# A change to a kernel

A Trainium2 kernel in Tile for eight cores. Each change is traced through the code before it is run; then its result is given, and at the end why.

## The inputs

From the reference program:

~~~python
kernel_name = 'mk_seq_postln_d1_jaxref_r8_1ad984'
~~~

The reference program's inputs, by name, type and shape, before any split over the cores:

~~~text
L0_attn_x: bfloat16 [8, 512, 256]
L0_attn_Wq: bfloat16 [256, 256]
L0_attn_Wk: bfloat16 [64, 256]
L0_attn_Wv: bfloat16 [64, 256]
L0_attn_Wo: bfloat16 [256, 256]
L0_ffn_w_gate: bfloat16 [256, 1024]
L0_ffn_w_up: bfloat16 [256, 1024]
L0_ffn_w_down: bfloat16 [1024, 256]
~~~

## The kernel

This version passes the check below.

~~~python
import numpy as np
import ml_dtypes
import concourse.bass as bass
import concourse.tile as tile
from concourse import mybir
BF = mybir.dt.bfloat16
F32 = mybir.dt.float32
A = mybir.AluOpType
F = mybir.ActivationFunctionType
SCALE = 8.0 ** -0.5
EPS = 1e-5
S, D, H, G = 512, 256, 32, 8
SETS = [(0, 0), (0, 1), (0, 2), (1, 0), (1, 1), (1, 2), (2, 0), (2, 1)]
BLOCKS = [(0, 128), (128, 128), (256, 128), (384, 128)]
def input_shard_spec():
    return {"L0_attn_x": (("core_a", "core_b", "hbm"), None, None)}
def _consts():
    ident = np.eye(128, dtype=np.float32)
    pq = np.zeros((128, 256), np.float32)
    for i in range(3):
        for r in range(4):
            for d in range(8):
                rho, col = 32 * i + 8 * r + d, 32 * r + 8 * i + d
                pq[rho, col] = 1.0
                e, sgn = (d - 4, 1.0) if d >= 4 else (d + 4, -1.0)
                pq[32 * i + 8 * r + e, 128 + col] = sgn
    pkv = np.zeros((128, 192), np.float32)
    for g in range(G):
        for d in range(8):
            c = 8 * g + d
            pkv[c, c] = 1.0
            e, sgn = (d - 4, 1.0) if d >= 4 else (d + 4, -1.0)
            pkv[8 * g + e, 64 + c] = sgn
            pkv[64 + c, 128 + c] = 1.0
    sel = np.zeros((128, 8, 128), np.float32)
    ones = np.zeros((128, 24), np.float32)
    par_of = (np.arange(128) // 32) % 2
    ones[:, 16] = par_of == 0
    ones[:, 17] = par_of == 1
    for s, (t, i) in enumerate(SETS):
        for r in range(4):
            for d in range(8):
                sel[8 * s + d, s, 32 * r + 8 * i + d] = 1.0
            ones[32 * r + 24 + i, 2 * s + r % 2] = 1.0
            ones[32 * r + 27 + i, 2 * s + r % 2] = 1.0
    inv = 1.0 / 10000.0 ** (np.arange(0, 8, 2, dtype=np.float32) / 8)
    fr = np.einsum("i,j->ij", np.arange(S, dtype=np.float32), inv.astype(np.float32))
    emb = np.concatenate([fr, fr], -1)
    cos = np.tile(np.cos(emb).T, (16, 1))
    sin = np.tile(np.sin(emb).T, (16, 1))
    parts = [ident, pq, pkv, ones, cos, sin, sel.reshape(128, 1024)]
    return [p.astype(np.float32) for p in parts]
def kernel(tc, ins, outs):
    nc = tc.nc
    out = outs[0]
    x = ins["L0_attn_x"]
    ident, pq, pkv, ones, cos, sin, sel = _consts()
    bf = ml_dtypes.bfloat16
    c_early = nc.inline_tensor(np.concatenate([ident, pq, pkv, ones], 1).astype(bf), name="c_early")
    c_trig = nc.inline_tensor(np.concatenate([cos, sin], 1).astype(bf), name="c_trig")
    c_sel = nc.inline_tensor(sel[:64].astype(bf), name="c_sel")
    NE = 128 + 256 + 192 + 24
    import contextlib
    with contextlib.ExitStack() as es:
        cp = es.enter_context(tc.tile_pool(name="const", bufs=1))
        wp = es.enter_context(tc.tile_pool(name="work", bufs=2))
        pp = es.enter_context(tc.tile_pool(name="probs", bufs=4))
        ce = cp.tile([128, NE], BF, name="ce")
        trig = cp.tile([128, 2, S], BF, name="trig")
        selt = cp.tile([64, 8, 128], BF, name="selt")
        xs = cp.tile([128, 4, D], BF, name="xs")
        wq = cp.tile([96, 3, D], BF, name="wq")
        wkv = cp.tile([128, D], BF, name="wkv")
        wo = cp.tile([128, 2, D], BF, name="wo")
        wg = cp.tile([128, 2, 1024], BF, name="wg")
        wu = cp.tile([128, 2, 1024], BF, name="wu")
        wd = cp.tile([128, 2, 4, D], BF, name="wd")
        nc.sync.dma_start(out=xs[:], in_=x[0, :, :].rearrange("(t p) d -> p t d", p=128))
        nc.scalar.dma_start(out=ce[:], in_=c_early[:, :])
        nc.gpsimd.dma_start(out=wkv[:64, :], in_=ins["L0_attn_Wk"][:, :])
        nc.gpsimd.dma_start(out=wkv[64:, :], in_=ins["L0_attn_Wv"][:, :])
        nc.sync.dma_start(out=wq[:, 0:2, :], in_=ins["L0_attn_Wq"][0:192, :].rearrange("(t p) d -> p t d", p=96))
        nc.sync.dma_start(out=wq[:64, 2, :], in_=ins["L0_attn_Wq"][192:256, :])
        nc.scalar.dma_start(out=trig[:], in_=c_trig[:, :].rearrange("p (a s) -> p a s", a=2))
        nc.gpsimd.dma_start(out=selt[:], in_=c_sel[:, :].rearrange("p (a s) -> p a s", a=8))
        nc.sync.dma_start(out=wo[:], in_=ins["L0_attn_Wo"][:, :].rearrange("(t p) d -> p t d", p=128))
        nc.sync.dma_start(out=wg[:], in_=ins["L0_ffn_w_gate"][:, :].rearrange("(t p) i -> p t i", p=128))
        nc.sync.dma_start(out=wu[:], in_=ins["L0_ffn_w_up"][:, :].rearrange("(t p) i -> p t i", p=128))
        nc.sync.dma_start(out=wd[:], in_=ins["L0_ffn_w_down"][:, :].rearrange("(h j r) n -> j h r n", h=2, r=4))
        idt = ce[:, 0:128]
        pqt = ce[:, 128:384]
        pkvt = ce[:, 384:576]
        onesf = cp.tile([128, 24], F32, name="onesf")
        nc.vector.tensor_copy(onesf[:], ce[:, 576:600])
        mhalf = cp.tile([128, 1], F32, name="mhalf")
        nc.gpsimd.memset(mhalf[:], -0.5)
        xT = cp.tile([128, 2, S], BF, name="xT")
        wqT = cp.tile([128, 2, 3, 256], BF, name="wqT")
        wkvT = cp.tile([128, 2, 192], BF, name="wkvT")
        woT = cp.tile([128, 2, D], BF, name="woT")
        QT = cp.tile([128, 3, S], BF, name="QT")
        KR = cp.tile([64, S], BF, name="KR")
        KF = cp.tile([128, 8, S], BF, name="KF")
        KP = [[cp.tile([128, S], BF, name="KP%d_%d" % (i, j)) for j in range(2)] for i in range(8)]
        V = cp.tile([128, 4, G, 9], BF, name="V")
        nc.gpsimd.memset(V[:, :, :, 8:9], 1.0)
        with tc.tile_pool(name="ps0", bufs=4, space=bass.MemoryType.PSUM) as ps0:
            for kt in range(2):
                pt = ps0.tile([128, S], BF, name="pt", tag="ps")
                for tt in range(4):
                    nc.tensor.transpose(pt[:, tt * 128:(tt + 1) * 128], xs[:, tt, kt * 128:(kt + 1) * 128], idt)
                if kt == 0:
                    nc.vector.tensor_copy(xT[:, kt, :], pt[:])
                else:
                    nc.scalar.copy(xT[:, kt, :], pt[:])
            for kt in range(2):
                pw = ps0.tile([128, 192], F32, name="pw", tag="ps")
                nc.tensor.matmul(pw[:], wkv[:, kt * 128:(kt + 1) * 128], pkvt, start=True, stop=True)
                nc.vector.tensor_copy(wkvT[:, kt, :], pw[:])
            for t in range(3):
                n = 96 if t < 2 else 64
                pw = ps0.tile([128, 2, 256], F32, name="pwq", tag="ps")
                for kt in range(2):
                    nc.tensor.matmul(pw[:, kt, :], wq[:n, t, kt * 128:(kt + 1) * 128], pqt[:n, :], start=True, stop=True)
                nc.scalar.copy(wqT[:, :, t, :], pw[:])
            def rope(dst, np_, lhs_a, lhs_r):
                pa = ps0.tile([128, S], F32, name="pa", tag="ps")
                pr = ps0.tile([128, S], F32, name="pr", tag="ps")
                for kt in range(2):
                    nc.tensor.matmul(pa[:np_, :], lhs_a(kt), xT[:, kt, :], start=kt == 0, stop=kt == 1)
                for kt in range(2):
                    nc.tensor.matmul(pr[:np_, :], lhs_r(kt), xT[:, kt, :], start=kt == 0, stop=kt == 1)
                ta = wp.tile([128, S], F32, name="ta")
                tb = wp.tile([128, S], F32, name="tb")
                nc.vector.tensor_tensor(ta[:np_, :], pa[:np_, :], trig[:np_, 0, :], op=A.mult)
                nc.vector.tensor_tensor(tb[:np_, :], pr[:np_, :], trig[:np_, 1, :], op=A.mult)
                nc.vector.tensor_tensor(dst, ta[:np_, :], tb[:np_, :], op=A.add)
            rope(KR[:, :], 64, lambda kt: wkvT[:, kt, 0:64], lambda kt: wkvT[:, kt, 64:128])
            def build_kp(s):
                pk = ps0.tile([128, S], F32, name="pk", tag="ps")
                nc.tensor.matmul(pk[:], selt[:, s, :], KR[:], start=True, stop=True)
                nc.scalar.copy(KF[:, s, :], pk[:])
                for par in range(2):
                    eng = nc.vector if s == 0 else nc.gpsimd
                    eng.tensor_scalar(KP[s][par][:], KF[:, s, :], onesf[:, 16 + par:17 + par], onesf[:, 2 * s + par:2 * s + par + 1], op0=A.mult, op1=A.add)
            for t in range(3):
                rope(QT[:, t, :], 128, lambda kt: wqT[:, kt, t, 0:128], lambda kt: wqT[:, kt, t, 128:256])
                if t == 0:
                    build_kp(0)
                    build_kp(1)
                    build_kp(2)
                    for kt in range(4):
                        pv = ps0.tile([128, 64], F32, name="pv", tag="ps")
                        for k2 in range(2):
                            nc.tensor.matmul(pv[:], xT[:, k2, kt * 128:(kt + 1) * 128], wkvT[:, k2, 128:192], start=k2 == 0, stop=k2 == 1)
                        nc.vector.tensor_copy(V[:, kt, :, 0:8], pv[:].rearrange("p (g d) -> p g d", g=G))
            for s in range(3, 8):
                build_kp(s)
            for kt in range(2):
                pt = ps0.tile([128, D], BF, name="pto", tag="ps")
                for ot in range(2):
                    nc.tensor.transpose(pt[:, ot * 128:(ot + 1) * 128], wo[:, ot, kt * 128:(kt + 1) * 128], idt)
                nc.vector.tensor_copy(woT[:, kt, :], pt[:])
        psS = es.enter_context(tc.tile_pool(name="psS", bufs=2, space=bass.MemoryType.PSUM))
        psM = es.enter_context(tc.tile_pool(name="psM", bufs=2, space=bass.MemoryType.PSUM))
        psF = es.enter_context(tc.tile_pool(name="psF", bufs=1, space=bass.MemoryType.PSUM))
        def scores_exp(b0, bn, heads):
            nh = len(heads)
            sc = psS.tile([128, 1024], F32, name="sc")
            scv = sc[:].rearrange("p (h k q) -> p h k q", h=nh, k=4)
            half = nh // 2
            for kt in range(4):
                for j in range(half):
                    for jj in (j, j + half):
                        s, r = divmod(heads[jj], 4)
                        p = 64 * (r // 2)
                        nc.tensor.matmul(scv[:, jj, kt, :], KP[s][r % 2][p:p + 64, kt * 128:(kt + 1) * 128],
                                         QT[p:p + 64, SETS[s][0], b0:b0 + bn], start=True, stop=True)
            pr = pp.tile([128, 1024], BF, name="pr")
            nc.scalar.activation(pr[:], sc[:], F.Exp, scale=SCALE)
            return pr[:].rearrange("p (h k q) -> p h k q", h=nh, k=4)
        def av(o, pr, heads, bn):
            for j, h in enumerate(heads):
                for kt in range(4):
                    nc.tensor.matmul(o[:bn, h, :], pr[:, j, kt, :], V[:, kt, h // 4, :], start=kt == 0, stop=kt == 3)
        def layernorm(dst, y, bn):
            st = wp.tile([128, 6], F32, name="st")
            mv = wp.tile([128, 2], F32, name="mv")
            ve = wp.tile([128, 1], F32, name="ve")
            rs = wp.tile([128, 1], F32, name="rs")
            nc.vector.bn_stats(st[:bn, :], y)
            nc.vector.bn_aggr(mv[:bn, :], st[:bn, :])
            nc.vector.tensor_scalar(ve[:bn, :], mv[:bn, 1:2], EPS, None, op0=A.add)
            nc.gpsimd.tensor_tensor(rs[:bn, :], ve[:bn, :], mhalf[:bn, :], op=A.pow)
            nc.vector.tensor_scalar(dst, y, mv[:bn, 0:1], rs[:bn, :], op0=A.subtract, op1=A.mult)
        def post(bi, o):
            b0, bn = BLOCKS[bi]
            last = bi == len(BLOCKS) - 1
            def gap(n=1):
                if not last:
                    for _ in range(n):
                        yield
            rd = wp.tile([128, H], F32, name="rd")
            on = wp.tile([128, H, 8], BF, name="on")
            nc.vector.reciprocal(rd[:bn, :], o[:bn, :, 8])
            nc.vector.tensor_tensor(on[:bn], o[:bn, :, 0:8], rd[:bn, :].unsqueeze(2).to_broadcast([bn, H, 8]), op=A.mult)
            yield from gap(2)
            onf = on[:].rearrange("p h d -> p (h d)")
            pt = psM.tile([128, 2, 128], BF, name="pt2", tag="om")
            for kt in range(2):
                nc.tensor.transpose(pt[:, kt, :bn], onf[:bn, kt * 128:(kt + 1) * 128], idt[:bn, :bn])
            oT = wp.tile([128, 2, 128], BF, name="oT")
            nc.vector.tensor_copy(oT[:, :, :bn], pt[:, :, :bn])
            yield from gap()
            pw = psM.tile([128, D], F32, name="pwo", tag="om")
            for kt in range(2):
                nc.tensor.matmul(pw[:bn, :], oT[:, kt, :bn], woT[:, kt, :], start=kt == 0, stop=kt == 1)
            y = wp.tile([128, D], F32, name="y")
            tt, p0 = divmod(b0, 128)
            nc.vector.tensor_tensor(y[:bn, :], pw[:bn, :], xs[p0:p0 + bn, tt, :], op=A.add)
            x1 = wp.tile([128, D], BF, name="x1", bufs=3)
            layernorm(x1[:bn, :], y[:bn, :], bn)
            yield from gap(3)
            pt = psM.tile([128, 2, 128], BF, name="pt3", tag="om")
            for kt in range(2):
                nc.tensor.transpose(pt[:, kt, :bn], x1[:bn, kt * 128:(kt + 1) * 128], idt[:bn, :bn])
            x1T = wp.tile([128, 2, 128], BF, name="x1T")
            nc.vector.tensor_copy(x1T[:, :, :bn], pt[:, :, :bn])
            yield from gap()
            hs = []
            def up_half(pool_tile, w, hf, r0):
                for r in (r0, r0 + 1):
                    for kt in range(2):
                        nc.tensor.matmul(pool_tile[:, r, :bn], w[:, kt, bass.ds(hf * 512 + r, 128, step=4)], x1T[:, kt, :bn], start=kt == 0, stop=kt == 1)
            for hf in range(2):
                pg = psF.tile([128, 4, 128], F32, name="pg", tag="g")
                up_half(pg, wg, hf, 0)
                yield from gap()
                up_half(pg, wg, hf, 2)
                yield from gap()
                th = wp.tile([128, 4, 128], F32, name="th")
                nc.scalar.activation(th[:, :, :bn], pg[:, :, :bn], F.Tanh, scale=0.5)
                pu = psF.tile([128, 4, 128], F32, name="pu", tag="u")
                up_half(pu, wu, hf, 0)
                yield from gap()
                up_half(pu, wu, hf, 2)
                g1 = wp.tile([128, 4, 128], F32, name="g1")
                h = wp.tile([128, 4, 128], F32, name="h")
                nc.vector.scalar_tensor_tensor(g1[:, :, :bn], th[:, :, :bn], 1.0, pg[:, :, :bn], op0=A.add, op1=A.mult)
                nc.vector.tensor_tensor(h[:, :, :bn], g1[:, :, :bn], pu[:, :, :bn], op=A.mult)
                yield from gap()
                a = wp.tile([128, 4, 128], F32, name="a")
                nc.vector.tensor_scalar(a[:, :, :bn].bitcast(mybir.dt.int32), h[:, :, :bn].bitcast(mybir.dt.int32), 0x7FFFFFFF, None, op0=A.bitwise_and)
                mx = wp.tile([128, 2, 128], F32, name="mx")
                mn = wp.tile([128, 2, 128], F32, name="mn")
                av_ = a[:].rearrange("p (u v) q -> p u v q", v=2)
                nc.vector.tensor_tensor(mx[:, :, :bn], av_[:, :, 0, :bn], av_[:, :, 1, :bn], op=A.max)
                nc.vector.tensor_tensor(mn[:, :, :bn], av_[:, :, 0, :bn], av_[:, :, 1, :bn], op=A.min)
                lo = wp.tile([128, 128], F32, name="lo")
                hi = wp.tile([128, 128], F32, name="hi")
                th2 = wp.tile([128, 128], F32, name="th2")
                nc.vector.tensor_tensor(lo[:, :bn], mx[:, 0, :bn], mx[:, 1, :bn], op=A.min)
                nc.vector.tensor_tensor(hi[:, :bn], mn[:, 0, :bn], mn[:, 1, :bn], op=A.max)
                nc.vector.tensor_tensor(th2[:, :bn], lo[:, :bn], hi[:, :bn], op=A.max)
                mk = wp.tile([128, 4, 128], BF, name="mk")
                nc.vector.tensor_tensor(mk[:, :, :bn], a[:, :, :bn], th2[:, :bn].unsqueeze(1).to_broadcast([128, 4, bn]), op=A.is_ge)
                hh = wp.tile([128, 4, 128], BF, name="hh", tag="hh", bufs=3)
                nc.gpsimd.tensor_tensor(hh[:, :, :bn], mk[:, :, :bn], h[:, :, :bn], op=A.mult)
                hs.append(hh)
            yield from gap(4)
            pd = psF.tile([128, D], F32, name="pd", tag="g")
            for hf in range(2):
                for r in range(4):
                    nc.tensor.matmul(pd[:bn, :], hs[hf][:, r, :bn], wd[:, hf, r, :], start=hf == 0 and r == 0, stop=hf == 1 and r == 3)
                    if r % 2:
                        yield from gap()
            y2 = wp.tile([128, D], F32, name="y2")
            nc.vector.scalar_tensor_tensor(y2[:bn, :], pd[:bn, :], 0.5, x1[:bn, :], op0=A.mult, op1=A.add)
            ob = wp.tile([128, D], BF, name="ob", tag="ob%d" % bi, bufs=1)
            every = cp.tile([128, 8, D], BF, name="every%d" % bi)
            layernorm(ob[:bn, :], y2[:bn, :], bn)
            with tc.collective(replica_groups=[list(range(8))], shared_outs=[every[:]], sems=1) as cc:
                (recv,) = cc.sems
                cc.remote_dma_broadcast_einops(every[:], ob[:], remote_sem=recv, repeat="R p f -> S p R f")
                cc.wait_inc(recv, 16, acquire=[every[:]])
            nc.sync.dma_start(out=out[:, b0:b0 + bn, :].rearrange("r p f -> p r f"), in_=every[:bn])
            yield
        chunks = []
        for bi, (b0, bn) in enumerate(BLOCKS):
            if bn == 128:
                hl = [[4 * s + par, 4 * s + par + 2] for s in range(8) for par in range(2)]
            else:
                hl = [[4 * s + r for r in range(4)] for s in range(8)]
            for heads in hl:
                chunks.append((bi, b0, bn, heads, heads is hl[-1]))
        LAG = 2
        os_, prs = {}, {}
        active = []
        def advance():
            for g in list(active):
                if next(g, "end") == "end":
                    active.remove(g)
        def do_av(c):
            bi, b0, bn, heads, last = chunks[c]
            if bi not in os_:
                os_[bi] = psM.tile([128, H, 9], F32, name="o", tag="om")
            av(os_[bi], prs.pop(c), heads, bn)
            if last:
                active.append(post(bi, os_[bi]))
        with tc.manual_schedule(engines={mybir.EngineType.PE, mybir.EngineType.Activation, mybir.EngineType.DVE, mybir.EngineType.Pool}):
            for c, (bi, b0, bn, heads, last) in enumerate(chunks):
                prs[c] = scores_exp(b0, bn, heads)
                if c >= LAG:
                    do_av(c - LAG)
                advance()
            for c in range(len(chunks) - LAG, len(chunks)):
                do_av(c)
            while active:
                advance()
~~~

## The check

Each version is built for the chip and then run in the instruction-level simulator with its race detector on. The run must end, and the outputs must be finite and agree with the reference within bounds. A version can fail by a data race, a semaphore race, a deadlock, NaN or inf, wrong values, a read of memory that it has not written, or a refusal by the build. The simulator fills memory that was never written with NaN and refuses most reads of bytes that still belong to an earlier tile. Tile gives a tile its slot at its first write; tiles of one tag take their slots in the order in which the code first writes them, while other ready work may be reordered; a deadlock over slots is found when the kernel is built.

## Change 1, to the kernel above

~~~diff
--- before.py
+++ after.py
@@ -41,6 +41,7 @@
         for r in range(4):
             for d in range(8):
                 sel[8 * s + d, s, 32 * r + 8 * i + d] = 1.0
+                sel[64 + 8 * s + d, s, 32 * r + 8 * i + d] = 1.0
             ones[32 * r + 24 + i, 2 * s + r % 2] = 1.0
             ones[32 * r + 27 + i, 2 * s + r % 2] = 1.0
     inv = 1.0 / 10000.0 ** (np.arange(0, 8, 2, dtype=np.float32) / 8)
@@ -48,26 +49,36 @@
     emb = np.concatenate([fr, fr], -1)
     cos = np.tile(np.cos(emb).T, (16, 1))
     sin = np.tile(np.sin(emb).T, (16, 1))
-    parts = [ident, pq, pkv, ones, cos, sin, sel.reshape(128, 1024)]
-    return [p.astype(np.float32) for p in parts]
+    kcs = np.concatenate([cos[:64], sin[64:]], 0)
+    return ident, pq, pkv, ones, cos, sin, kcs, sel
 def kernel(tc, ins, outs):
     nc = tc.nc
     out = outs[0]
     x = ins["L0_attn_x"]
-    ident, pq, pkv, ones, cos, sin, sel = _consts()
+    ident, pq, pkv, ones, cos, sin, kcs, sel = _consts()
     bf = ml_dtypes.bfloat16
-    c_early = nc.inline_tensor(np.concatenate([ident, pq, pkv, ones], 1).astype(bf), name="c_early")
-    c_trig = nc.inline_tensor(np.concatenate([cos, sin], 1).astype(bf), name="c_trig")
-    c_sel = nc.inline_tensor(sel[:64].astype(bf), name="c_sel")
-    NE = 128 + 256 + 192 + 24
+    cat = lambda *ps: np.ascontiguousarray(np.concatenate(ps, 1))
+    c_a = nc.inline_tensor(cat(ident, pkv).astype(bf), name="c_a")
+    c_b = nc.inline_tensor(cat(kcs).astype(bf), name="c_b")
+    c_c = nc.inline_tensor(cat(pq, cos[:, :128], sin[:, :128], sel[:, 0, :]).astype(bf), name="c_c")
+    c_d = nc.inline_tensor(cat(cos[:, 128:], sin[:, 128:]).astype(bf), name="c_d")
+    c_e = nc.inline_tensor(np.ascontiguousarray(sel[:, 1:].reshape(128, 896)).astype(bf), name="c_e")
+    c_f = nc.inline_tensor(np.ascontiguousarray(ones), name="c_f")
     import contextlib
     with contextlib.ExitStack() as es:
         cp = es.enter_context(tc.tile_pool(name="const", bufs=1))
         wp = es.enter_context(tc.tile_pool(name="work", bufs=2))
         pp = es.enter_context(tc.tile_pool(name="probs", bufs=4))
-        ce = cp.tile([128, NE], BF, name="ce")
-        trig = cp.tile([128, 2, S], BF, name="trig")
-        selt = cp.tile([64, 8, 128], BF, name="selt")
+        psS = es.enter_context(tc.tile_pool(name="psS", bufs=2, space=bass.MemoryType.PSUM))
+        psM = es.enter_context(tc.tile_pool(name="psM", bufs=2, space=bass.MemoryType.PSUM))
+        psF = es.enter_context(tc.tile_pool(name="psF", bufs=1, space=bass.MemoryType.PSUM))
+        es.enter_context(tc.manual_schedule(engines={mybir.EngineType.PE, mybir.EngineType.Activation, mybir.EngineType.DVE, mybir.EngineType.Pool}))
+        ca = cp.tile([128, 320], BF, name="ca")
+        kcst = cp.tile([128, S], BF, name="kcst")
+        cc_ = cp.tile([128, 640], BF, name="cc_")
+        trig = cp.tile([128, 2, 384], BF, name="trig")
+        selt = cp.tile([128, 7, 128], BF, name="selt")
+        onesf = cp.tile([128, 24], F32, name="onesf")
         xs = cp.tile([128, 4, D], BF, name="xs")
         wq = cp.tile([96, 3, D], BF, name="wq")
         wkv = cp.tile([128, D], BF, name="wkv")
@@ -75,114 +86,171 @@
         wg = cp.tile([128, 2, 1024], BF, name="wg")
         wu = cp.tile([128, 2, 1024], BF, name="wu")
         wd = cp.tile([128, 2, 4, D], BF, name="wd")
-        nc.sync.dma_start(out=xs[:], in_=x[0, :, :].rearrange("(t p) d -> p t d", p=128))
-        nc.scalar.dma_start(out=ce[:], in_=c_early[:, :])
-        nc.gpsimd.dma_start(out=wkv[:64, :], in_=ins["L0_attn_Wk"][:, :])
-        nc.gpsimd.dma_start(out=wkv[64:, :], in_=ins["L0_attn_Wv"][:, :])
+        xv = x[0, :, :].rearrange("(t p) d -> p t d", p=128)
+        nc.scalar.dma_start(out=ca[:], in_=c_a[:, :])
+        nc.sync.dma_start(out=wkv[:64, :], in_=ins["L0_attn_Wk"][:, :])
+        nc.sync.dma_start(out=wkv[64:, :], in_=ins["L0_attn_Wv"][:, :])
+        nc.scalar.dma_start(out=xs[:, 0:2, :], in_=xv[:, 0:2, :])
+        nc.sync.dma_start(out=xs[:, 2:4, :], in_=xv[:, 2:4, :])
+        nc.scalar.dma_start(out=kcst[:], in_=c_b[:, :])
         nc.sync.dma_start(out=wq[:, 0:2, :], in_=ins["L0_attn_Wq"][0:192, :].rearrange("(t p) d -> p t d", p=96))
+        nc.sync.dma_start(out=cc_[:], in_=c_c[:, :])
+        nc.sync.dma_start(out=onesf[:], in_=c_f[:, :])
         nc.sync.dma_start(out=wq[:64, 2, :], in_=ins["L0_attn_Wq"][192:256, :])
-        nc.scalar.dma_start(out=trig[:], in_=c_trig[:, :].rearrange("p (a s) -> p a s", a=2))
-        nc.gpsimd.dma_start(out=selt[:], in_=c_sel[:, :].rearrange("p (a s) -> p a s", a=8))
+        nc.sync.dma_start(out=selt[:], in_=c_e[:, :].rearrange("p (a s) -> p a s", a=7))
+        nc.sync.dma_start(out=trig[:], in_=c_d[:, :].rearrange("p (a s) -> p a s", a=2))
         nc.sync.dma_start(out=wo[:], in_=ins["L0_attn_Wo"][:, :].rearrange("(t p) d -> p t d", p=128))
         nc.sync.dma_start(out=wg[:], in_=ins["L0_ffn_w_gate"][:, :].rearrange("(t p) i -> p t i", p=128))
         nc.sync.dma_start(out=wu[:], in_=ins["L0_ffn_w_up"][:, :].rearrange("(t p) i -> p t i", p=128))
         nc.sync.dma_start(out=wd[:], in_=ins["L0_ffn_w_down"][:, :].rearrange("(h j r) n -> j h r n", h=2, r=4))
-        idt = ce[:, 0:128]
-        pqt = ce[:, 128:384]
-        pkvt = ce[:, 384:576]
-        onesf = cp.tile([128, 24], F32, name="onesf")
-        nc.vector.tensor_copy(onesf[:], ce[:, 576:600])
+        idt = ca[:, 0:128]
+        pkvt = ca[:, 128:320]
+        pqt = cc_[:, 0:256]
+        trig0 = cc_[:, 256:512].rearrange("p (a s) -> p a s", a=2)
+        sel0 = cc_[:, 512:640]
+        zero = cp.tile([128, 512], BF, name="zero")
+        nc.vector.memset(zero[:], 0.0)
         mhalf = cp.tile([128, 1], F32, name="mhalf")
         nc.gpsimd.memset(mhalf[:], -0.5)
         xT = cp.tile([128, 2, S], BF, name="xT")
-        wqT = cp.tile([128, 2, 3, 256], BF, name="wqT")
+        wqT = cp.tile([128, 3, 2, 256], BF, name="wqT")
         wkvT = cp.tile([128, 2, 192], BF, name="wkvT")
         woT = cp.tile([128, 2, D], BF, name="woT")
         QT = cp.tile([128, 3, S], BF, name="QT")
-        KR = cp.tile([64, S], BF, name="KR")
+        KR = cp.tile([128, S], BF, name="KR")
         KF = cp.tile([128, 8, S], BF, name="KF")
         KP = [[cp.tile([128, S], BF, name="KP%d_%d" % (i, j)) for j in range(2)] for i in range(8)]
         V = cp.tile([128, 4, G, 9], BF, name="V")
         nc.gpsimd.memset(V[:, :, :, 8:9], 1.0)
-        with tc.tile_pool(name="ps0", bufs=4, space=bass.MemoryType.PSUM) as ps0:
-            for kt in range(2):
-                pt = ps0.tile([128, S], BF, name="pt", tag="ps")
-                for tt in range(4):
-                    nc.tensor.transpose(pt[:, tt * 128:(tt + 1) * 128], xs[:, tt, kt * 128:(kt + 1) * 128], idt)
-                if kt == 0:
-                    nc.vector.tensor_copy(xT[:, kt, :], pt[:])
+        work = [0.0]
+        def mm(o_, l_, r_, start, stop):
+            nc.tensor.matmul(o_, l_, r_, start=start, stop=stop)
+            n = 1
+            for k in r_.shape[1:]:
+                n *= k
+            work[0] += n * l_.shape[0] / 128.0
+        def tr(o_, i_, id_):
+            nc.tensor.transpose(o_, i_, id_)
+            work[0] += i_.shape[1] * i_.shape[0] / 128.0
+        def warm(dst, n):
+            nc.tensor.matmul(dst, zero[:, 0:128], zero[:, 0:n], start=True, stop=True)
+            work[0] += n
+        du = psF.tile([128, 512], F32, name="du", tag="u")
+        for _ in range(6):
+            warm(du[:], 512)
+        pkw = psF.tile([128, 2, 192], F32, name="pkw", tag="g")
+        for kt in range(2):
+            mm(pkw[:, kt, :], wkv[:, kt * 128:(kt + 1) * 128], pkvt, True, True)
+        nc.vector.tensor_copy(wkvT[:], pkw[:])
+        pt = [psM.tile([128, 2, 256], BF, name="ptx", tag="om") for _ in range(2)]
+        for hf in range(2):
+            for tt in range(2):
+                for kt in range(2):
+                    tr(pt[hf][:, kt, tt * 128:(tt + 1) * 128], xs[:, 2 * hf + tt, kt * 128:(kt + 1) * 128], idt)
+        nc.vector.tensor_copy(xT[:, :, 0:256], pt[0][:])
+        nc.scalar.copy(xT[:, :, 256:512], pt[1][:])
+        scA = psS.tile([128, 1024], F32, name="sc")
+        scB = psS.tile([128, 1024], F32, name="sc")
+        def wq_t(t, dst):
+            n = 96 if t < 2 else 64
+            for kt in range(2):
+                mm(dst[:, kt * 256:(kt + 1) * 256], wq[:n, t, kt * 128:(kt + 1) * 128], pqt[:n, :], True, True)
+        def q_mm(t, c0, cn, da, dr):
+            for o_, lo in ((da, 0), (dr, 128)):
+                for kt in range(2):
+                    mm(o_, wqT[:, t, kt, lo:lo + 128], xT[:, kt, c0:c0 + cn], kt == 0, kt == 1)
+        def q_rope(dst, pa, pr, shape, cos_, sin_):
+            ta = wp.tile([128, 384], BF, name="ta")
+            tb = wp.tile([128, 384], BF, name="tb")
+            n = 1
+            for k in shape:
+                n *= k
+            va, vb = ta[:, 0:n], tb[:, 0:n]
+            if len(shape) == 2:
+                va, vb = (v.rearrange("p (t q) -> p t q", t=shape[0]) for v in (va, vb))
+            nc.vector.tensor_tensor(va, pa, cos_, op=A.mult)
+            nc.vector.tensor_tensor(vb, pr, sin_, op=A.mult)
+            nc.vector.tensor_tensor(dst, va, vb, op=A.add)
+        pka = psF.tile([128, 512], F32, name="pka", tag="g")
+        for hf in range(2):
+            for kt in range(2):
+                mm(pka[:, hf * 256:(hf + 1) * 256], wkvT[:, kt, 0:128], xT[:, kt, hf * 256:(hf + 1) * 256], kt == 0, kt == 1)
+        for hf in range(2):
+            cs = slice(hf * 256, (hf + 1) * 256)
+            nc.vector.tensor_tensor(KR[:, cs], pka[:, cs], kcst[:, cs], op=A.mult)
+        wq_t(0, scA[:, 0:512])
+        nc.scalar.copy(wqT[:, 0].rearrange("p k c -> p (k c)"), scA[:, 0:512])
+        pk = psF.tile([128, 512], F32, name="pk", tag="u")
+        mm(pk[:], sel0, KR[:], True, True)
+        q_mm(0, 0, 128, scB[:, 0:128], scB[:, 128:256])
+        nc.scalar.activation(KP[0][0][:], pk[:], F.Identity, scale=onesf[:, 16:17], bias=onesf[:, 0:1])
+        q_rope(QT[:, 0, 0:128], scB[:, 0:128], scB[:, 128:256], (128,), trig0[:, 0, :], trig0[:, 1, :])
+        nc.vector.tensor_scalar(KP[0][1][:], pk[:], onesf[:, 17:18], onesf[:, 1:2], op0=A.mult, op1=A.add)
+        def setup_rest():
+            def kp_set(s, tag, engs):
+                pk = psF.tile([128, 512], F32, name="pk", tag=tag)
+                mm(pk[:], selt[:, s - 1, :], KR[:], True, True)
+                nc.vector.tensor_copy(KF[:, s, :], pk[:])
+                for par in range(2):
+                    engs[par].tensor_scalar(KP[s][par][:], KF[:, s, :], onesf[:, 16 + par:17 + par], onesf[:, 2 * s + par:2 * s + par + 1], op0=A.mult, op1=A.add)
+            kp_set(1, "g", (nc.vector, nc.vector))
+            pv = psM.tile([128, 4, 64], F32, name="pv", tag="om")
+            for kt in range(4):
+                for k2 in range(2):
+                    mm(pv[:, kt, :], xT[:, k2, kt * 128:(kt + 1) * 128], wkvT[:, k2, 128:192], k2 == 0, k2 == 1)
+            nc.vector.tensor_copy(V[:, :, :, 0:8], pv[:].rearrange("p k (g d) -> p k g d", g=G))
+            yield
+            kp_set(2, "u", (nc.vector, nc.gpsimd))
+            yield
+            for t in (1, 2):
+                pw = psF.tile([128, 512], F32, name="pwq", tag="gu"[t - 1])
+                wq_t(t, pw)
+                nc.vector.tensor_copy(wqT[:, t].rearrange("p k c -> p (k c)"), pw[:])
+            yield
+            pa = psF.tile([128, 2, 128], F32, name="pa", tag="g")
+            pr = psF.tile([128, 2, 128], F32, name="pr", tag="u")
+            for t in (1, 2):
+                q_mm(t, 0, 128, pa[:, t - 1, :], pr[:, t - 1, :])
+            q_rope(QT[:, 1:3, 0:128], pa[:], pr[:], (2, 128), *(trig0[:, k:k + 1, :].to_broadcast([128, 2, 128]) for k in range(2)))
+            yield
+            tag = ["g", "u"]
+            def rest_q(t):
+                pa = psF.tile([128, 384], F32, name="pa", tag="g")
+                pr = psF.tile([128, 384], F32, name="pr", tag="u")
+                q_mm(t, 128, 384, pa[:], pr[:])
+                q_rope(QT[:, t, 128:512], pa[:], pr[:], (384,), trig[:, 0, :], trig[:, 1, :])
+            for step in (3, "q0", 4, "q1", 5, 6, "q2", 7):
+                if isinstance(step, int):
+                    kp_set(step, tag[step % 2], (nc.gpsimd, nc.gpsimd))
                 else:
-                    nc.scalar.copy(xT[:, kt, :], pt[:])
-            for kt in range(2):
-                pw = ps0.tile([128, 192], F32, name="pw", tag="ps")
-                nc.tensor.matmul(pw[:], wkv[:, kt * 128:(kt + 1) * 128], pkvt, start=True, stop=True)
-                nc.vector.tensor_copy(wkvT[:, kt, :], pw[:])
-            for t in range(3):
-                n = 96 if t < 2 else 64
-                pw = ps0.tile([128, 2, 256], F32, name="pwq", tag="ps")
-                for kt in range(2):
-                    nc.tensor.matmul(pw[:, kt, :], wq[:n, t, kt * 128:(kt + 1) * 128], pqt[:n, :], start=True, stop=True)
-                nc.scalar.copy(wqT[:, :, t, :], pw[:])
-            def rope(dst, np_, lhs_a, lhs_r):
-                pa = ps0.tile([128, S], F32, name="pa", tag="ps")
-                pr = ps0.tile([128, S], F32, name="pr", tag="ps")
-                for kt in range(2):
-                    nc.tensor.matmul(pa[:np_, :], lhs_a(kt), xT[:, kt, :], start=kt == 0, stop=kt == 1)
-                for kt in range(2):
-                    nc.tensor.matmul(pr[:np_, :], lhs_r(kt), xT[:, kt, :], start=kt == 0, stop=kt == 1)
-                ta = wp.tile([128, S], F32, name="ta")
-                tb = wp.tile([128, S], F32, name="tb")
-                nc.vector.tensor_tensor(ta[:np_, :], pa[:np_, :], trig[:np_, 0, :], op=A.mult)
-                nc.vector.tensor_tensor(tb[:np_, :], pr[:np_, :], trig[:np_, 1, :], op=A.mult)
-                nc.vector.tensor_tensor(dst, ta[:np_, :], tb[:np_, :], op=A.add)
-            rope(KR[:, :], 64, lambda kt: wkvT[:, kt, 0:64], lambda kt: wkvT[:, kt, 64:128])
-            def build_kp(s):
-                pk = ps0.tile([128, S], F32, name="pk", tag="ps")
-                nc.tensor.matmul(pk[:], selt[:, s, :], KR[:], start=True, stop=True)
-                nc.scalar.copy(KF[:, s, :], pk[:])
-                for par in range(2):
-                    eng = nc.vector if s == 0 else nc.gpsimd
-                    eng.tensor_scalar(KP[s][par][:], KF[:, s, :], onesf[:, 16 + par:17 + par], onesf[:, 2 * s + par:2 * s + par + 1], op0=A.mult, op1=A.add)
-            for t in range(3):
-                rope(QT[:, t, :], 128, lambda kt: wqT[:, kt, t, 0:128], lambda kt: wqT[:, kt, t, 128:256])
-                if t == 0:
-                    build_kp(0)
-                    build_kp(1)
-                    build_kp(2)
-                    for kt in range(4):
-                        pv = ps0.tile([128, 64], F32, name="pv", tag="ps")
-                        for k2 in range(2):
-                            nc.tensor.matmul(pv[:], xT[:, k2, kt * 128:(kt + 1) * 128], wkvT[:, k2, 128:192], start=k2 == 0, stop=k2 == 1)
-                        nc.vector.tensor_copy(V[:, kt, :, 0:8], pv[:].rearrange("p (g d) -> p g d", g=G))
-            for s in range(3, 8):
-                build_kp(s)
-            for kt in range(2):
-                pt = ps0.tile([128, D], BF, name="pto", tag="ps")
+                    rest_q(int(step[1]))
+                yield
+            pt = psM.tile([128, 2, D], BF, name="pto", tag="om")
+            for kt in range(2):
                 for ot in range(2):
-                    nc.tensor.transpose(pt[:, ot * 128:(ot + 1) * 128], wo[:, ot, kt * 128:(kt + 1) * 128], idt)
-                nc.vector.tensor_copy(woT[:, kt, :], pt[:])
-        psS = es.enter_context(tc.tile_pool(name="psS", bufs=2, space=bass.MemoryType.PSUM))
-        psM = es.enter_context(tc.tile_pool(name="psM", bufs=2, space=bass.MemoryType.PSUM))
-        psF = es.enter_context(tc.tile_pool(name="psF", bufs=1, space=bass.MemoryType.PSUM))
-        def scores_exp(b0, bn, heads):
+                    tr(pt[:, kt, ot * 128:(ot + 1) * 128], wo[:, ot, kt * 128:(kt + 1) * 128], idt)
+            nc.vector.tensor_copy(woT[:], pt[:])
+        def scores_exp(b0, bn, heads, pad):
             nh = len(heads)
             sc = psS.tile([128, 1024], F32, name="sc")
             scv = sc[:].rearrange("p (h k q) -> p h k q", h=nh, k=4)
             half = nh // 2
+            if pad > 0:
+                warm(sc[:, 0:pad], pad)
             for kt in range(4):
                 for j in range(half):
                     for jj in (j, j + half):
                         s, r = divmod(heads[jj], 4)
                         p = 64 * (r // 2)
-                        nc.tensor.matmul(scv[:, jj, kt, :], KP[s][r % 2][p:p + 64, kt * 128:(kt + 1) * 128],
-                                         QT[p:p + 64, SETS[s][0], b0:b0 + bn], start=True, stop=True)
+                        mm(scv[:, jj, kt, :], KP[s][r % 2][p:p + 64, kt * 128:(kt + 1) * 128],
+                           QT[p:p + 64, SETS[s][0], b0:b0 + bn], True, True)
             pr = pp.tile([128, 1024], BF, name="pr")
             nc.scalar.activation(pr[:], sc[:], F.Exp, scale=SCALE)
             return pr[:].rearrange("p (h k q) -> p h k q", h=nh, k=4)
         def av(o, pr, heads, bn):
             for j, h in enumerate(heads):
                 for kt in range(4):
-                    nc.tensor.matmul(o[:bn, h, :], pr[:, j, kt, :], V[:, kt, h // 4, :], start=kt == 0, stop=kt == 3)
+                    mm(o[:bn, h, :], pr[:, j, kt, :], V[:, kt, h // 4, :], kt == 0, kt == 3)
         def layernorm(dst, y, bn):
             st = wp.tile([128, 6], F32, name="st")
             mv = wp.tile([128, 2], F32, name="mv")
@@ -208,13 +276,13 @@
             onf = on[:].rearrange("p h d -> p (h d)")
             pt = psM.tile([128, 2, 128], BF, name="pt2", tag="om")
             for kt in range(2):
-                nc.tensor.transpose(pt[:, kt, :bn], onf[:bn, kt * 128:(kt + 1) * 128], idt[:bn, :bn])
+                tr(pt[:, kt, :bn], onf[:bn, kt * 128:(kt + 1) * 128], idt[:bn, :bn])
             oT = wp.tile([128, 2, 128], BF, name="oT")
             nc.vector.tensor_copy(oT[:, :, :bn], pt[:, :, :bn])
             yield from gap()
             pw = psM.tile([128, D], F32, name="pwo", tag="om")
             for kt in range(2):
-                nc.tensor.matmul(pw[:bn, :], oT[:, kt, :bn], woT[:, kt, :], start=kt == 0, stop=kt == 1)
+                mm(pw[:bn, :], oT[:, kt, :bn], woT[:, kt, :], kt == 0, kt == 1)
             y = wp.tile([128, D], F32, name="y")
             tt, p0 = divmod(b0, 128)
             nc.vector.tensor_tensor(y[:bn, :], pw[:bn, :], xs[p0:p0 + bn, tt, :], op=A.add)
@@ -223,7 +291,7 @@
             yield from gap(3)
             pt = psM.tile([128, 2, 128], BF, name="pt3", tag="om")
             for kt in range(2):
-                nc.tensor.transpose(pt[:, kt, :bn], x1[:bn, kt * 128:(kt + 1) * 128], idt[:bn, :bn])
+                tr(pt[:, kt, :bn], x1[:bn, kt * 128:(kt + 1) * 128], idt[:bn, :bn])
             x1T = wp.tile([128, 2, 128], BF, name="x1T")
             nc.vector.tensor_copy(x1T[:, :, :bn], pt[:, :, :bn])
             yield from gap()
@@ -231,7 +299,7 @@
             def up_half(pool_tile, w, hf, r0):
                 for r in (r0, r0 + 1):
                     for kt in range(2):
-                        nc.tensor.matmul(pool_tile[:, r, :bn], w[:, kt, bass.ds(hf * 512 + r, 128, step=4)], x1T[:, kt, :bn], start=kt == 0, stop=kt == 1)
+                        mm(pool_tile[:, r, :bn], w[:, kt, bass.ds(hf * 512 + r, 128, step=4)], x1T[:, kt, :bn], kt == 0, kt == 1)
             for hf in range(2):
                 pg = psF.tile([128, 4, 128], F32, name="pg", tag="g")
                 up_half(pg, wg, hf, 0)
@@ -271,7 +339,7 @@
             pd = psF.tile([128, D], F32, name="pd", tag="g")
             for hf in range(2):
                 for r in range(4):
-                    nc.tensor.matmul(pd[:bn, :], hs[hf][:, r, :bn], wd[:, hf, r, :], start=hf == 0 and r == 0, stop=hf == 1 and r == 3)
+                    mm(pd[:bn, :], hs[hf][:, r, :bn], wd[:, hf, r, :], hf == 0 and r == 0, hf == 1 and r == 3)
                     if r % 2:
                         yield from gap()
             y2 = wp.tile([128, D], F32, name="y2")
@@ -295,7 +363,7 @@
                 chunks.append((bi, b0, bn, heads, heads is hl[-1]))
         LAG = 2
         os_, prs = {}, {}
-        active = []
+        active = [setup_rest()]
         def advance():
             for g in list(active):
                 if next(g, "end") == "end":
@@ -307,13 +375,14 @@
             av(os_[bi], prs.pop(c), heads, bn)
             if last:
                 active.append(post(bi, os_[bi]))
-        with tc.manual_schedule(engines={mybir.EngineType.PE, mybir.EngineType.Activation, mybir.EngineType.DVE, mybir.EngineType.Pool}):
-            for c, (bi, b0, bn, heads, last) in enumerate(chunks):
-                prs[c] = scores_exp(b0, bn, heads)
-                if c >= LAG:
-                    do_av(c - LAG)
-                advance()
-            for c in range(len(chunks) - LAG, len(chunks)):
-                do_av(c)
-            while active:
-                advance()
+        for c, (bi, b0, bn, heads, last) in enumerate(chunks):
+            pad = 0 if c == 0 else int(min(512, max(0, 900 - work[0])))
+            work[0] = 0.0
+            prs[c] = scores_exp(b0, bn, heads, pad)
+            if c >= LAG:
+                do_av(c - LAG)
+            advance()
+        for c in range(len(chunks) - LAG, len(chunks)):
+            do_av(c)
+        while active:
+            advance()
~~~

### Trace

1. The diff, hunk by hunk.
 - `_consts`: `sel` gains rows 64..127, a `kcs` table is built, and raw arrays are returned.
 - Constants: six DRAM tensors `c_a`..`c_f` replace three. The tiles are `ca`, `kcst`, `cc_`, `trig`, `selt` and an F32 `onesf`.
 - Pools: `ps0` goes. `psS`, `psM` and `psF` open first, and `manual_schedule` now covers everything.
 - Loads: moved between the sync and scalar queues.
 - Setup: `KR` has 128 partitions, `wqT` is `[128, 3, 2, 256]`, and `zero` and `warm` matmuls are added. Setup PSUM uses tags `g`, `u`, `om` and `sc`.
 - `setup_rest` is a generator advanced between chunks.
 - `scores_exp` takes `pad`; `mm`/`tr` wrap the PE calls and count work.
 - Driver: `active = [setup_rest()]`.

2. Constant widths. `c_a` is 128+192 = 320, matching `ca`; `pkvt = ca[:, 128:320]`. `c_c` is 256+128+128+128 = 640; `trig0` takes 256:512 and `sel0` 512:640. `c_d` is 2·384 = 768, viewed with a=2. `c_e` is 7·128 = 896, viewed with a=7 and read as `selt[:, s - 1, :]`. `c_f` stays float32 into an F32 tile, so that DMA does not cast. All shapes meet.

3. Does the new K path compute the same rope? `wkvT[:, kt, 0:128]` holds K in columns 0..63 and rotated K in 64..127. `pka` therefore has K on partitions 0..63 and its rotation on 64..127. `kcs` gives cos rows to the first half and sin rows 64..127 to the second; the tables repeat every 8 rows, so row 64+c equals row c. `KR` holds both products, and `sel` with a one at `8*s+d` and at `64+8*s+d` adds them in the matmul. The sum is K·cos + rot·sin. The products round to bf16 before the add, an error of the size `KR` already had.

4. Q path. `wq_t` writes `dst[:, kt*256:(kt+1)*256]`, copied into `wqT[:, t]` as (k c); `q_mm` reads `wqT[:, t, kt, lo:lo+128]` with lo 0 and 128, as `pq` lays them out. For t=2, n=64 and the rows come from `wq[:64, 2, :]`. `q_rope` makes `va`/`vb` of 128, 2·128 or 384 columns inside `[128, 384]`. For shape (2, 128) the trig operand is `[128, 1, 128]` broadcast to `[128, 2, 128]`. Each multiply has one PSUM input, within the Trainium skill's limit for VectorE (PSUM page). The add rounds bf16 operands once more, which is close to the existing bf16 `QT`.

5. PSUM space. `psS`: 2 buffers of 4096 B, 4 banks. `psM`: tag `om`, 2 banks; the largest tile is `pv`, `o` or the like, `o` being 1152 B, `pwo` 1024 B. `psF`: `g` and `u`, 2048 B each, 2 banks. The total is 8 banks. Would `scA` and `scB` make new tags? Both pass `name="sc"`. The `KP` tiles come from a list comprehension with `bufs=1` and must all live at once, so the passed name sets the tag. The sum stays at 8.

6. Accumulation bits. Does a `start` in a shared bank break an open group? In `pka` the pair kt=0,1 for hf=0 finishes before hf=1 begins. `q_mm` into `scB` finishes columns 0:128 before 128:256. `pv` and `pa[:, t - 1, :]` likewise close each group before the next. The Trainium skill's PSUM page says the clear touches bits, not data, so finished columns survive.

7. Slots with program order per engine. `u`: du, pk(0), pk(2), pwq2, pr, pk(3), pr(q0), pr(q1), pk(5), pr(q2), pk(7). `g`: pkw, pka, pk(1), pwq1, pa, pa(q0), pk(4), pa(q1), pk(6), pa(q2). Each tile's last reader is written before the next tile's first write, so every wait points backwards. `du` has no reader, only PE writes, so it releases after them.
 `om`: ptx0, ptx1, pv, o0 (first written at c=2), pto (at c=12), o1 (at c=18). While o0 holds one slot, pv has left the other for pto. Block 0's `pt2` is first written at c=19, after o1 takes pto's slot and o0 has been read. No cycle.
 `sc`: scA and scB are read by the scalar copy and `q_rope` before chunks 0 and 1 need their slots.

8. Is every generator result written before its reader? Chunk c uses set s = c//2 in block 0.
 - Advance at c=0: KP[1] and V, needed at c=2 (`do_av(0)` and s=1).
 - c=1: KP[2], needed at c=4.
 - c=2: wqT 1 and 2. c=3: QT[1:3] columns 0:128, needed at c=6.
 - c=4: step 3, needed at c=6. c=5: q0.
 - c=6: step 4, needed at c=8. c=7: q1.
 - c=8: step 5, needed at c=10. c=9: step 6, needed at c=12. c=10: q2.
 - c=11: step 7, needed at c=14. c=12: `woT`.
 Block 1 starts at c=16 with b0=128; QT columns 128:512 are complete since c=10. `post(0)` becomes active at c=17 and reads `woT` later. Every producer precedes its reader.

9. Chunk 0 itself. It reads KP[0][0], written by `nc.scalar.activation(KP[0][0][:], pk[:], F.Identity, ...)` with mask column 16 and bias column 0, and QT[:, 0, 0:128]. Chunk 1 reads KP[0][1], mask 17 and bias 1. These equal `16 + par` and `2*s + par` for s=0. The skill's ScalarE page allows per-partition scale and bias operands and lists identity among functions. ScalarE and VectorE both read `pk`: would that collide? Tile orders a same-bank pair of two engines within one tensor.

10. The `warm` write into `sc`. `pad` is at most 512, so it stays in bank 0. The operands are `zero`, memset by VectorE. Score matmuls then overwrite with `start=True`, and 2 heads · 4 · 128 = 1024 columns cover the whole tile before Exp.
 Could row tiles share a bank? The score for jj=0 starts at row 0 and writes bank 0; jj=1 starts at row 64 and writes bank 1. The warm matmul uses all 128 rows, which overlap the rows of the bank 0 matmul that follows, so these are not disjoint row tiles. The skill's PSUM warning concerns different row tiles of one tiling mode, and this pair is not that.

11. Remaining places. `mm` takes `l_.shape[0]` and `r_.shape[1:]`, plain integers. GpSimd only gets `KF` in SBUF, never `pk`. `V`'s ones column comes from the Pool memset, columns 0:8 from the `pv` copy. `KF[:, 0]` is unwritten and also unread. DMA loads on scalar precede its compute. The collective block is unchanged and was inside the manual schedule already. SBUF growth is a few KiB, against a total far from full.

12. No fault follows from the steps. The riskiest new access is the score read of KP[s] and QT while setup is still interleaved; it closes with the order `for step in (3, "q0", 4, "q1", 5, 6, "q2", 7)`, which finishes each set by the chunk that needs it. Small leftover risk lies in the added bf16 rounding and in builder rules not printed. The forecast is a pass.

Verdict before the run: it passes the check (chance of passing: 87 in 100).

### Result

The version passed the check.

## Why change 1 passed

A near version read memory that it had not written, or went out of bounds:

~~~text
concourse.bass_interp.WorkerFailure: Worker process crashed during simulation: 1 (exit code 1), 2 (exit code 1), 3 (exit code 1), 4 (exit code 1), 5 (exit code 1), 6 (exit code 1), 7 (exit code 1), 8 (exit code 1)
Worker 1 raised RuntimeError: Attempt to read data for sbuf tensor KP7_0_168 (id: 42) accessed memory that's uninitialized
(The other workers' errors are in this exception's `raised`, and on stderr.)
~~~

From that version to this one:

~~~diff
--- before.py
+++ after.py
@@ -214,16 +214,15 @@
             q_rope(QT[:, 1:3, 0:128], pa[:], pr[:], (2, 128), *(trig0[:, k:k + 1, :].to_broadcast([128, 2, 128]) for k in range(2)))
             yield
-            kp_set(3, "g", (nc.gpsimd, nc.gpsimd))
-            yield
-            kp_set(4, "u", (nc.gpsimd, nc.gpsimd))
-            yield
-            for t in range(3):
+            tag = ["g", "u"]
+            def rest_q(t):
                 pa = psF.tile([128, 384], F32, name="pa", tag="g")
                 pr = psF.tile([128, 384], F32, name="pr", tag="u")
                 q_mm(t, 128, 384, pa[:], pr[:])
                 q_rope(QT[:, t, 128:512], pa[:], pr[:], (384,), trig[:, 0, :], trig[:, 1, :])
-                yield
-                yield
-                kp_set(5 + t, "gug"[t], (nc.gpsimd, nc.gpsimd))
+            for step in (3, "q0", 4, "q1", 5, 6, "q2", 7):
+                if isinstance(step, int):
+                    kp_set(step, tag[step % 2], (nc.gpsimd, nc.gpsimd))
+                else:
+                    rest_q(int(step[1]))
                 yield
             pt = psM.tile([128, 2, D], BF, name="pto", tag="om")
~~~

The place where this could most easily have broken is the setup work interleaved with the attention chunks. Each chunk calls `scores_exp` before `advance()`, so a `KP[s]` that `advance()` writes during trip c can be read from trip c+1 on. In block 0 (c=0 to 15) chunk c reads `KP[c//2][c%2]`, so `KP[7][0]` is first read at c=14.

The line that keeps this right is `for step in (3, "q0", 4, "q1", 5, 6, "q2", 7):` with one `yield` per step. Four `advance()` trips (c=0 to 3) come first, so the steps run at c=4 to 11. Set 7 is written at c=11, three trips before that first read.

The near version ran sets 3 and 4 at c=4 and 5. It then used three trips per `t`, with two bare `yield` lines before `kp_set(5 + t, ...)`. That put set 5 at c=8, set 6 at c=11 and set 7 at c=14. At c=14 `scores_exp` was written before that `advance()`, so its read of `KP[7][0]` preceded any write. The message names `KP7_0_168` as uninitialized. Sets 5 and 6 still arrived before c=10 and c=12.

The rule comes from the code's order, and the message confirms it.

The trace in hindsight. The forecast was right. Step 8 decided it: its trip table puts step 7 at c=11 against first use at c=14, and a recount agrees.

Step 11 is false at "SBUF growth is a few KiB". By tile bytes per partition, the constants, `zero` and `kcst` add 2000, while `ta` and `tb` fall from 8192 to 3072, so the total shrinks by 3120. It is also false at "GpSimd only gets `KF`": Pool also reads `onesf`, `ve`, `mhalf`, `mk` and `h`. Step 1 is false at "moved between the sync and scalar queues": the two `wkv` loads and the `selt` load leave the gpsimd queue for sync, which does not affect the verdict.

Step 3's error size and step 10's reading of the row-tile warning were not derived from a printed line. The pass settles the bf16 rounding and the builder's acceptance for this check. It does not settle the chip's row-tile behaviour, which was not run.

To carry over. When setup is moved into a generator advanced once per chunk, count its yields and compare each tile's writing trip with the first chunk that reads it, noting whether the read is written before `advance()` in that trip.
